# A change to a kernel

A Trainium2 kernel in raw Bass. Each change is traced through the code before it is run; then its result is given, and at the end why.

## The inputs

The reference program's inputs, by name, type and shape:

~~~text
x: float32 [8, 128, 512]
ctx_4096: float32 [8, 128, 512]
mask_1x1xSxS2_bk0: bool [1, 1, 128, 128]
mask_Bx1x4096_ff1: float32 [8, 1, 512]
g_xattn: float32 [2]
g_ffn: float32 [2]
L0_xattn_Wq: float32 [512, 4096]
L0_xattn_Wk: float32 [512, 1024]
L0_xattn_Wv: float32 [512, 1024]
L0_xattn_Wo: float32 [4096, 512]
L0_ffn_W_base: float32 [512, 512]
L0_ffn_b_base: float32 [512]
L0_ffn_lora_A: float32 [16, 8, 512]
L0_ffn_lora_B: float32 [16, 512, 8]
L0_ffn_router_W: float32 [16, 512]
L0_ffn_router_b: float32 [16]
L0_ffn_domain_prior: float32 [16]
L0_ffn_active: int32 [4]
L1_xattn_Wq: float32 [64, 128]
L1_xattn_bq: float32 [64]
L1_xattn_Wk: float32 [64, 128]
L1_xattn_bk: float32 [64]
L1_xattn_Wv: float32 [64, 128]
L1_xattn_bv: float32 [64]
L1_xattn_Wo: float32 [128, 64]
L1_xattn_bo: float32 [128]
L1_ffn_W_gate: float32 [512, 8]
L1_ffn_b_gate: float32 [8]
L1_ffn_W_e: float32 [8, 512, 512]
L1_ffn_b_e: float32 [8, 512]
~~~

## The kernel

This version passes the check below. Parts that the changes do not touch are left out, as marked.

~~~python
from contextlib import ExitStack
import concourse.bass as bass
from concourse import mybir
F32 = mybir.dt.float32
# ... lines 5 to 10 stand in the diff
P = 128
B = 8
D = 512
KT = D // P
N = B * P
KV = 8
G = 4
# ... lines 18 to 22 left out
ET, RANK = 16, 8
H1, DH = 8, 8
E1 = H1 * DH
# ... lines 26 to 37 stand in the diff
        ARENA = 212_000
        base = (nc.sbuf_base + 31) // 32 * 32
        stack.enter_context(nc.sbuf_tensor("arena", [P, ARENA // 4], F32, align_bytes=32))
        place = [base]
        def sb(name, shape, dt=F32):
            size = 4
            for n in shape[1:]:
                size *= n
            if dt is U8:
                size //= 4
            at = place[0]
            place[0] = at + (size + 31) // 32 * 32
            assert place[0] <= base + ARENA, (name, place[0] - base)
            return nc.alloc_sbuf_tensor_at(name, shape, dt, offset=at)
        def over(name, shape):
            at = place[0]
            raw = sb(name, shape)
            place[0] = at
            return raw
        X = sb("X", [P, B, D])
# ... lines 58 to 63 stand in the diff
        sin = sb("sin", [P, P])
        mask8 = sb("mask8", [P, P], U8)
        maskf = sb("maskf", [P, P])
        cap = sb("cap", [P, P])
        ones = sb("ones", [P, P])
        tanh_g = sb("tanh_g", [P, 4])
# ... lines 70 to 78 left out
        iota = sb("iota", [P, ET])
# ... lines 80 to 106 left out
        bg = sb("bg", [P, EX])
        lower = sb("lower", [P, EX, EX])
        at_1 = place[0]
# ... lines 110 to 120 left out
        at_2 = place[0]
# ... lines 122 to 134 left out
        place[0] = at_1
# ... lines 136 to 153 left out
        lg_n = sb("lg_n", [P, 2, ET])
        lg_sum = sb("lg_sum", [P, 2])
        lg_inv = sb("lg_inv", [P, 2])
# ... lines 157 to 171 stand in the diff
        m_full = sb("m_full", [P, 2, D])
        s_max = sb("s_max", [P, 2, 4])
        s_sub = sb("s_sub", [P, 2, D])
        p_w = sb("p_w", [P, 2, D])
        p_t = sb("p_t", [P, 2, D])
# ... lines 177 to 194 stand in the diff
        cap_ok, gates_ok = sem("cap_ok"), sem("gates_ok")
        stat_ok, aggr_ok, eps_ok, rstd_ok = sem("stat_ok"), sem("aggr_ok"), sem("eps_ok"), sem("rstd_ok")
        h_ok, ht_mm, hth_ok, htl_ok = sem("h_ok"), sem("ht_mm"), sem("hth_ok"), sem("htl_ok")
        cth_ok, ctl_ok = sem("cth_ok"), sem("ctl_ok")
        wkh_ok, wkl_ok, wvh_ok, wvl_ok = sem("wkh_ok"), sem("wkl_ok"), sem("wvh_ok"), sem("wvl_ok")
        wqh_ok, wql_ok, wo_hi_ok, wo_lo_ok = sem("wqh_ok"), sem("wql_ok"), sem("wo_hi_ok"), sem("wo_lo_ok")
        kp_mm, vp_mm, qp_mm, rot_ok, rope_ok, v_ok = sem("kp_mm"), sem("vp_mm"), sem("qp_mm"), sem("rot_ok"), sem("rope_ok"), sem("v_ok")
        s_mm, th_ok, ex_ok, e_ok = sem("s_mm"), sem("th_ok"), sem("ex_ok"), sem("e_ok")
        pv_mm, rec_ok, at_ok, at_mm = sem("pv_mm"), sem("rec_ok"), sem("at_ok"), sem("at_mm")
        ah_ok, al_ok, wo_mm, x1_ok = sem("ah_ok"), sem("al_ok"), sem("wo_mm"), sem("x1_ok")
        wb_in, ar_in, lb_in = sem("wb_in"), sem("ar_in"), sem("lb_in")
        wbh_ok, wbl_ok, bbg_ok = sem("wbh_ok"), sem("wbl_ok"), sem("bbg_ok")
        z_mm, lg_ok, lgm_ok, lge_ok = sem("z_mm"), sem("lg_ok"), sem("lgm_ok"), sem("lge_ok")
        lgs_ok, lgi_ok, al2_ok, zw_ok = sem("lgs_ok"), sem("lgi_ok"), sem("al2_ok"), sem("zw_ok")
        zt_mm, zt_ok, yb_mm, y_mm, tb_ok, x2_ok = sem("zt_mm"), sem("zt_ok"), sem("yb_mm"), sem("y_mm"), sem("tb_ok"), sem("x2_ok")
        ctxs_in = [sem("ctxs_in0"), sem("ctxs_in1")]
        maskb_in, kz_ok, va_ok = sem("maskb_in"), sem("kz_ok"), sem("va_ok")
        hc_ok, mm_ok, mf_ok = sem("hc_ok"), sem("mm_ok"), sem("mf_ok")
        pq_mm, pq_ev, cv_ok, kb_ok = sem("pq_mm"), sem("pq_ev"), sem("cv_ok"), sem("kb_ok")
        s2_mm, mx_ok, sb_ok, p_ok = sem("s2_mm"), sem("mx_ok"), sem("sb_ok"), sem("p_ok")
# ... lines 215 to 222 stand in the diff
        N_SMALL, N_LATE = 10, 12
        LAST = KV - 1
        PAIRS = KV // 2
        HALF = N // 2
        def heads(t):
            return t.rearrange("p (a c) -> p a c", a=4)
        def bcast(t, n):
            return t.unsqueeze(1).to_broadcast([t.shape[0], n, t.shape[-1]])
# ... lines 231 to 235 left out
        def _(sp):
            def load_wk(g):
                sp.dma_start(wk_raw[:, :, :], wk0.rearrange("(k p) (g n) -> g p k n", p=P, g=KV)[g]).then_inc(wk_in, 16)
# ... lines 239 to 266 left out
            for g in range(1, KV):
                sp.wait_ge(kp_mm, CREDIT + 2 * g)
                load_wk(g)
                if g % 2 == 0:
                    sp.wait_ge(vp_mm, CREDIT + 2 * g)
                    load_wv(g // 2)
                sp.wait_ge(wo_lo_ok, CREDIT + G * g)
                load_wo(g)
                sp.wait_ge(qp_mm, CREDIT + 8 * g)
                load_wq(g)
            sp.wait_ge(qp_mm, CREDIT + 8 * KV)
            sp.dma_start(wb_raw[:, :, :], wbase_t.rearrange("(k p) n -> p k n", p=P)).then_inc(wb_in, 16)
            sp.dma_start(ar_raw[:, :, 0:P], lora_a_t.rearrange("(k p) n -> p k n", p=P)).then_inc(ar_in, 16)
            sp.dma_start(ar_raw[:, :, P:ZR], router_t.rearrange("(k p) n -> p k n", p=P)).then_inc(ar_in, 16)
            sp.dma_start(lb[:, :], lora_b).then_inc(lb_in, 16)
            sp.dma_start(bb[:, :], bbase.unsqueeze(0).to_broadcast([P, D])).then_inc(lb_in, 16)
            sp.wait_ge(x1_ok, CREDIT + B * KV)
            def load_ctx(b, j):
                sp.dma_start(ctx_s[:, j, :], ctx[b]).then_inc(ctxs_in[j], 16)
            load_ctx(0, 0)
# ... lines 287 to 307 stand in the diff
        def _(gp):
            start_counts(gp, (ones_ok, eps_ok, rstd_ok, wkl_ok, wvl_ok, wql_ok, wo_lo_ok, rope_ok, wbl_ok, x2_ok, kz_ok,
                              va_ok, kb_ok, wel_ok))
            nc.gpsimd.memset(ln_eps[:, :], LN_EPS)
            nc.gpsimd.memset(minus_half[:, :], -0.5).then_inc(ones_ok, 1)
            nc.gpsimd.memset(ones[:, :], 1.0).then_inc(ones_ok, 1)
            nc.gpsimd.memset(v_ones[:, :, :, :], 1.0).then_inc(ones_ok, 1)
            gp.wait_ge(ones_ok, CREDIT + 3)
            def row_scale(n, b, j):
                gp.wait_ge(aggr_ok, CREDIT + B * n + b + 1)
                nc.gpsimd.tensor_tensor(var_eps[:, j:j + 1], mean_var[:, j, 1:2], ln_eps[:, :], ALU.add).then_inc(eps_ok, 1)
                nc.gpsimd.tensor_copy(mean[:, bass.ds(b, 1)], mean_var[:, j, 0:1])
                gp.wait_ge(eps_ok, CREDIT + B * n + b + 1)
                nc.gpsimd.tensor_tensor(rstd[:, bass.ds(b, 1)], var_eps[:, j:j + 1], minus_half[:, 0:1], ALU.pow).then_inc(rstd_ok, 1)
            def lo_part(dst, raw, hi, done):
                nc.gpsimd.tensor_tensor(dst, raw, hi.bitcast(F32), ALU.subtract).then_inc(done, 1)
# ... lines 324 to 335 left out
            def rope_sum(g, r):
# ... lines 337 to 339 left out
                else:
                    half, head = divmod(r - 2, G)
# ... lines 342 to 395 left out
            def keys(b, j):
                gp.wait_ge(mf_ok, CREDIT + b + 1)
                for grp in range(2):
                    gp.wait_ge(pq_ev, CREDIT + 4 * b + grp + 1)
                    for hd in range(4):
                        part = slice(32 * hd, 32 * hd + 32)
                        last = nc.gpsimd.tensor_tensor(
                            k_blk[part, j, grp, :, hd, :], heads(k_raw[part, grp, :]), heads(m_full[part, j, :]), ALU.mult)
                    last.then_inc(kb_ok, 1)
            gp.wait_ge(kz_ok, CREDIT + 1)
            gp.wait_ge(rstd_ok, CREDIT + 3 * B)
# ... lines 407 to 436 stand in the diff
                (ident[:, :], c_ident), (cos[:, :], c_cos), (sin[:, :], c_sin), (mask8[:, :], mask_tq),
                (gates[:, 0:2], g_xattn.unsqueeze(0).to_broadcast([P, 2])),
                (gates[:, 2:4], g_ffn.unsqueeze(0).to_broadcast([P, 2])),
# ... lines 440 to 442 left out
                (rb[:, :], router_b.unsqueeze(0).to_broadcast([P, ET])),
            ]
            assert len(small) == N_SMALL
# ... lines 446 to 452 stand in the diff
                ac.wait_ge(wk_in, 16 * g + 16)
                hi_part(wk_hi[:, :, :], wk_raw[:, :, :], wkh_ok)
# ... lines 455 to 499 left out
            def group(g, p, odd, last=False, first=False):
# ... lines 501 to 505 left out
                def weights(b):
                    bank = ps[:, 2 + b % 2, :]
# ... lines 508 to 590 left out
                batch(2 * i + 2, 0)
            batch(B - 1, 1, last=True)
# ... lines 593 to 635 stand in the diff
                ve.wait_ge(stat_ok, CREDIT + B * n + b + 1)
                ve.wait_ge(rstd_ok, CREDIT + B * n + b - 1)
                nc.vector.bn_aggr(mean_var[:, j, :], stats[:, j, :]).then_inc(aggr_ok, 1)
            def normalise(b, j, done, rows=h):
                nc.vector.tensor_scalar(rows[:, j, :], X[:, b, :], mean[:, bass.ds(b, 1)], rstd[:, bass.ds(b, 1)],
                                        ALU.subtract, ALU.mult).then_inc(done, 1)
            def ctx_lo(half):
                cols = slice(half * HALF, (half + 1) * HALF)
                for k in range(KT):
                    ve.wait_ge(cth_ok, CREDIT + KT * half + k + 1)
                    nc.vector.tensor_tensor(ct_lo[:, k, cols], q_t[:, k, cols], ct_hi[:, k, cols].bitcast(F32), ALU.subtract).then_inc(ctl_ok, 1)
            def first_rows_of(b):
                ve.wait_ge(rstd_ok, CREDIT + b + 1)
                if b >= 4:
                    ve.wait_ge(ht_mm, CREDIT + b - 3)
# ... lines 651 to 669 left out
            def rotate(g, r):
                bank = ps[:, r % 2, :]
# ... lines 672 to 725 left out
            def group(g, last=False):
# ... lines 727 to 731 left out
                def scale(b):
# ... lines 733 to 745 left out
                def add(b):
# ... lines 747 to 866 left out
            nc.vector.tensor_scalar(wo1g[:, :], wo1[:, :], tanh_g[0:E1, 1:2], None, ALU.mult).then_inc(wo1_ok, 1)
            nc.vector.tensor_scalar(bo1g[:, :], bo1_c[:, :], tanh_g[:, 1:2], None, ALU.mult).then_inc(wo1_ok, 1)
# ... lines 869 to 875 left out
            def output(b, j):
                ve.wait_ge(c2_mm, CREDIT + b + 1)
                ve.wait_ge(x3_ok, CREDIT + b - 1)
                nc.vector.scalar_tensor_tensor(t_c[:, j, :], ps[:, 2 + j, :], bo1g[:, 0:1], mask_bb[:, b, :],
# ... lines 880 to 886 stand in the diff
            output(2, 0)
            row_stats(3, 1, 1, x3_ok)
            final_rows(0, 0)
            for b in range(3, B + 3):
                if b < B:
                    output(b, b % 2)
                if b - 1 < B:
                    row_stats(3, b - 1, (b - 1) % 2, x3_ok)
# ... lines 895 to 935 stand in the diff
                    nc.tensor.matmul(dst, w_hi, x_hi, start=start and k == 0, stop=False)
                    nc.tensor.matmul(dst, w_hi, x_lo, start=False, stop=False)
                    last = nc.tensor.matmul(dst, w_lo, x_hi, start=False, stop=stop and k == n - 1)
                return last
            def turn_rows(n, b, j, bank, rows=h):
                pe.wait_ge(h_ok, CREDIT + B * n + b + 1)
                pe.wait_ge(htl_ok, CREDIT + B * n + b - 1)
                for k in range(KT):
                    last = nc.tensor.transpose(ps[:, bank, k * P:(k + 1) * P], rows[:, j, k * P:(k + 1) * P], ident[:, :])
                last.then_inc(ht_mm, 1)
# ... lines 946 to 987 left out
            def group(g, p, odd, last=False, first=False):
                def query_tile(q):
                    half, head = divmod(q, G)
# ... lines 991 to 1013 left out
                def weighted(b):
                    pe.wait_ge(e_ok, CREDIT + B * g + b + 1)
                    pe.wait_ge(at_ok, CREDIT + B * g + b)
                    for n in range(G):
                        at = (n % 2) * (P + 1)
# ... lines 1019 to 1125 left out
            def weighted(b, j, u):
# ... lines 1127 to 1131 left out
                for n in range(4):
                    head = 4 * grp + n
                    at = (patch * H1 + head) * VA
# ... lines 1135 to 1174 left out
            def output(b, j):
                pe.wait_ge(gelu_ok, CREDIT + b + 1)
                pe.wait_ge(tc_ok, CREDIT + b - 1)
                nc.tensor.matmul(ps[:, 2 + j, :], wo1g[:, :], o_t[:, b, :], start=True, stop=True).then_inc(c2_mm, 1)
            def row_tiles(b):
                return [(xt_hi[:, k, b * P:(b + 1) * P], xt_lo[:, k, b * P:(b + 1) * P]) for k in range(KT)]
            def gate(half):
                pe.wait_ge(htl_ok, CREDIT + 2 * B + 4 * half + 4)
# ... lines 1183 to 1221 stand in the diff
    phase = np.arange(P, dtype=np.float32)[None, :] * np.tile(inv_freq, 2)[:, None]
    sin = np.sin(phase)
    sin[P // 2:] *= -1.0
    aug = np.zeros((P, 3), np.float32)
    row = np.arange(P) % 32
    penalty = np.float32(1e9 * DH**0.5)
    aug[:, 0] = np.where(row == DH, penalty, 1.0)
# ... lines 1229 to 1236 stand in the diff
           L0_xattn_Wo, L0_ffn_W_base, L0_ffn_b_base, L0_ffn_lora_A, L0_ffn_lora_B, L0_ffn_router_W, L0_ffn_router_b,
           L0_ffn_domain_prior, L0_ffn_active, L1_xattn_Wq, L1_xattn_bq, L1_xattn_Wk, L1_xattn_bk, L1_xattn_Wv,
# ... lines 1239 to 1248 left out
    arrays = [
# ... lines 1250 to 1257 left out
        ("wq1p", pad_heads(np.asarray(L1_xattn_Wq).T)), ("bq1p", pad_heads(L1_xattn_bq).T),
        ("wk1p", pad_heads(np.asarray(L1_xattn_Wk).T)), ("bk1p", pad_heads(L1_xattn_bk).T),
# ... lines 1260 to 1266 stand in the diff
    for name, a in arrays:
        a = np.ascontiguousarray(a)
        feed["in_" + name] = a
        args.append(nc.dram_tensor("in_" + name, a.shape, mybir.dt.from_np(a.dtype), kind="ExternalInput").ap())
    args.append(nc.dram_tensor("out_x", (B, P, D), F32, kind="ExternalOutput").ap())
    flamingo_gated_two_layers(nc, *args)
    return run_bass_kernel_spmd(nc, [feed], core_ids=[0]).results[0]["out_x"]
~~~

## The check

Each version is built for the chip and then run in the instruction-level simulator with its race detector on. The run must end, and the outputs must be finite and agree with the reference within bounds. A version can fail by a data race, a semaphore race, a deadlock, NaN or inf, wrong values, a read of memory that it has not written, or a refusal by the build. The simulator fills memory that was never written with NaN and refuses most reads of bytes that still belong to an earlier tile.

## Change 1, to the kernel above

~~~diff
--- before.py
+++ after.py
@@ -5,6 +5,7 @@
 F32R = mybir.dt.float32r
 U8 = mybir.dt.uint8
 I32 = mybir.dt.int32
+U32 = mybir.dt.uint32
 ALU = mybir.AluOpType
 ACT = mybir.ActivationFunctionType
 AX = mybir.AxisListType
@@ -26,12 +27,16 @@
 VA = DH + 1
 PATCH = D // P
 EX = 8
+TOP = 2
+NT = (TOP * N + EX * (P - 1)) // P
+NC = NT + 1
+OWN, LENT = 3, 5
 CREDIT = 4
 INV_SQRT_DH = float(1.0 / DH**0.5)
 def flamingo_gated_two_layers(nc, x, ctx, ctx_t, mask_tq, mask_b, g_xattn, g_ffn, wq0, wk0, wv0, wo0,
                               wbase_t, bbase, lora_a_t, lora_b, router_t, router_b, prior, active,
                               wq1p, bq1p, wk1p, bk1p, wv1t, bv1, wo1t, bo1, wgate, bgate, we, be,
-                              c_ident, c_cos, c_sin, c_aug, c_iota, c_lower, out):
+                              c_ident, c_cos, c_sin, c_aug, c_iota, c_lower, c_route, out):
     with ExitStack() as stack:
         def sem(name):
             return stack.enter_context(nc.semaphore(name))
@@ -58,6 +63,7 @@
         at_xt = place[0]
         xt_hi = sb("xt_hi", [P, KT, N], F32R)
         xt_lo = sb("xt_lo", [P, KT, N], F32R)
+        at_h = place[0]
         h = sb("h", [P, 2, D])
         ident = sb("ident", [P, P])
         cos = sb("cos", [P, P])
@@ -157,15 +163,59 @@
         alpha = sb("alpha", [P, 2, ET])
         assert place[0] <= at_2
         place[0] = at_1
-        we_raw = sb("we_raw", [P, 2, KT, D])
-        we_hi = [sb(f"we_hi{j}", [P, KT, D], F32R) for j in range(2)]
-        we_lo = [sb(f"we_lo{j}", [P, KT, D], F32R) for j in range(2)]
-        t_d = sb("t_d", [P, 2, D])
-        r_d = sb("r_d", [P, 2, D])
-        assert place[0] <= at_2
-        place[0] = at_2
+        w_hi, w_raw, w_lo = [], [], []
+        for e in range(EX):
+            w_hi.append(sb(f"w_hi{e}", [P, KT, D], F32R))
+            w_raw.append(over(f"w_raw{e}", [P, KT, D]))
+            w_lo.append(sb(f"w_lo{e}", [P, KT, D], F32R))
+        place[0] = at_1
+        y_in = over("y_in", [P, B, TOP, D])
+        w_all = sb("w_all", [P, EX, 2, KT, D], F32R)
+        r_d = sb("r_d", [P, 3, D])
+        at_h2 = place[0]
+        h2 = sb("h2", [P, 2, D])
+        gl = sb("gl", [P, B, EX])
+        rank_a = sb("rank_a", [P, B, EX, EX])
+        rank_b = sb("rank_b", [P, B, EX, EX])
+        rank = sb("rank", [P, B, EX])
+        sel = sb("sel", [P, B, EX], F32R)
+        route = sb("route", [P, P + NC + 1 + B * TOP + 2 * NC])
+        tri_raw = over("tri_raw", [P, P])
+        tri = sb("tri", [P, P], F32R)
+        ones_r = sb("ones_r", [P, P], F32R)
+        n_e = sb("n_e", [P, EX])
+        t_e = sb("t_e", [P, EX])
+        t_before = sb("t_before", [P, EX])
+        t_upto = sb("t_upto", [P, EX])
+        slot = sb("slot", [P, B, EX])
+        slot2 = sb("slot2", [P, B * TOP])
+        above = sb("above", [P, B * TOP])
+        slot_lo = sb("slot_lo", [P, B * TOP])
+        of_tile = sb("of_tile", [P, NC])
+        of_tile_i = sb("of_tile_i", [P, NC], I32)
+        listed = sb("listed", [P, NC])
+        second = sb("second", [P, NC])
+        padding = sb("padding", [P, NC])
+        row_of = sb("row_of", [P, NC])
+        gather_i = sb("gather_i", [P, NC], U32)
+        scatter_i = sb("scatter_i", [P, NC], U32)
+        iota_lo, bounds = route[:, 0:P], route[:, P:P + NC + 1]
+        entry = route[:, P + NC + 1:P + NC + 1 + B * TOP]
+        spare = route[:, P + NC + 1 + B * TOP:P + 2 * NC + 1 + B * TOP]
+        tile_no = route[:, P + 2 * NC + 1 + B * TOP:P + 3 * NC + 1 + B * TOP]
+        place[0] = at_h
+        gx_hi = sb("gx_hi", [P, 2, KT, P], F32R)
+        place[0] = at_h2
+        gx_lo = sb("gx_lo", [P, 2, KT, P], F32R)
+        place[0] = at_xt
+        rows_in = sb("rows_in", [P, 3, D])
+        hot = sb("hot", [P, B * TOP, P], F32R)
+        tile_hot = sb("tile_hot", [P, B * TOP, NC], F32R)
+        of_rank = sb("of_rank", [P, B, TOP, EX])
+        be_b = sb("be_b", [P, EX, D])
+        assert place[0] <= at_xt + 8 * KT * N
+        place[0] = at_1 + 4 * OWN * 2 * KT * D + 7680
         ctx_s = sb("ctx_s", [P, 2, D])
-        mask_bb = sb("mask_bb", [P, B, D])
         q_pad = sb("q_pad", [P, 2, 2, D])
         k_raw = sb("k_raw", [P, 2, D])
         m_mul = sb("m_mul", [P, 2, D])
@@ -177,18 +227,17 @@
         v_aug = sb("v_aug", [P, 2, PATCH, H1, VA])
         o_inv = sb("o_inv", [P, 2, PATCH * H1])
         o_n = sb("o_n", [P, 2, PATCH * E1])
+        at_late = place[0]
+        mask_bb = sb("mask_bb", [P, B, D])
         o_t = sb("o_t", [E1, B, D])
         t_c = sb("t_c", [P, 2, D])
-        be_b = sb("be_b", [P, 2, D])
-        gl = sb("gl", [P, B, EX])
-        rank_a = sb("rank_a", [P, B, EX, EX])
-        rank_b = sb("rank_b", [P, B, EX, EX])
-        rank = sb("rank", [P, B, EX])
-        sel = sb("sel", [P, B, EX])
+        assert at_late >= at_1 + 4 * (OWN + 3) * 2 * KT * D and place[0] <= at_h2
         place[0] = at_xt
         k_blk = sb("k_blk", [P, 2, 2, PATCH, 4, P])
         assert place[0] <= at_xt + 8 * KT * N
         ps = stack.enter_context(nc.psum_tensor("ps", [P, 8, 512], F32))
+        h_rows = nc.dram_tensor("h_rows", (N, D), F32).ap()
+        y_rows = nc.dram_tensor("y_rows", (TOP * N + NC * P, D), F32).ap()
         consts_in, late_in, x_in, ctxt_in = sem("consts_in"), sem("late_in"), [sem(f"x_in{k}") for k in range(4)], [sem(f"ctxt_in{k}") for k in range(2)]
         wq_in, wk_in, wv_in, wo_in = sem("wq_in"), sem("wk_in"), sem("wv_in"), sem("wo_in")
         ones_ok, prep_v, prep_a, prep_mm = sem("ones_ok"), sem("prep_v"), sem("prep_a"), sem("prep_mm")
@@ -215,8 +264,14 @@
         wo1_ok, ot_mm, ot_ev = sem("wo1_ok"), sem("ot_mm"), sem("ot_ev")
         pt_mm, pt_ok, pv2_mm, oi_ok, on_ok = sem("pt_mm"), sem("pt_ok"), sem("pv2_mm"), sem("oi_ok"), sem("on_ok")
         gelu_ok, c2_mm, tc_ok, x3_ok = sem("gelu_ok"), sem("c2_mm"), sem("tc_ok"), sem("x3_ok")
-        we_in = [sem("we_in0"), sem("we_in1")]
-        be_in = [sem("be_in0"), sem("be_in1")]
+        we_in = [sem(f"we_in{e}") for e in range(EX)]
+        be_in, route_in, tri_in, tri_ok, hrow_out = sem("be_in"), sem("route_in"), sem("tri_in"), sem("tri_ok"), sem("hrow_out")
+        wel_v, tot_mm, pre_mm, slot_ok, hot_ok, list_mm = (sem("wel_v"), sem("tot_mm"), sem("pre_mm"), sem("slot_ok"), sem("hot_ok"),
+                                                           sem("list_mm"))
+        of_ok, gi_ok, si_ok = sem("of_ok"), sem("gi_ok"), sem("si_ok")
+        rows_ok, y_out, y_ok = ([sem(f"rows_ok{j}") for j in range(3)], [sem(f"y_out{j}") for j in range(3)],
+                                [sem(f"y_ok{j}") for j in range(KT)])
+        tr_mm, gh_ok, glo_ok, y0_ok = sem("tr_mm"), sem("gh_ok"), sem("glo_ok"), sem("y0_ok")
         weh_ok, wel_ok, gate_mm, gt_ok, gt_mm, sel_ok, rank_ok = (sem("weh_ok"), sem("wel_ok"), sem("gate_mm"), sem("gt_ok"), sem("gt_mm"),
                                                            sem("sel_ok"), sem("rank_ok"))
         y2_mm, td_ok, r_ok, x4_ok, out_done = sem("y2_mm"), sem("td_ok"), sem("r_ok"), sem("x4_ok"), sem("out_done")
@@ -287,21 +342,42 @@
             load_ctx(1, 1)
             for b in range(B):
                 sp.dma_start(mask_bb[:, b, :], mask_b[b, 0:1, :].to_broadcast([P, D])).then_inc(maskb_in, 16)
-            def load_expert(e, j):
-                sp.dma_start(we_raw[:, j, :, :], we[e].rearrange("(k p) n -> p k n", p=P)).then_inc(we_in[j], 16)
-                sp.dma_start(be_b[:, j, :], be[e].unsqueeze(0).to_broadcast([P, D])).then_inc(be_in[j], 16)
+            def load_expert(e):
+                sp.dma_start(w_raw[e][:, :, :], we[e].rearrange("(k p) n -> p k n", p=P)).then_inc(we_in[e], 16)
             sp.wait_ge(x2_ok, CREDIT + B)
-            load_expert(0, 0)
-            load_expert(1, 1)
+            for e in range(OWN):
+                load_expert(e)
             for b in range(2, B):
                 sp.wait_ge(pq_mm, CREDIT + 5 * (b - 1))
                 load_ctx(b, b % 2)
-            for e in range(2, EX):
-                sp.wait_ge(wel_ok, CREDIT + 4 * (e - 1))
-                sp.wait_ge(td_ok, CREDIT + B * (e - 1))
-                load_expert(e, e % 2)
+            sp.wait_ge(ot_mm, CREDIT + B)
+            for e in range(OWN, OWN + 3):
+                load_expert(e)
+            def keep_rows(b):
+                sp.wait_ge(h_ok, CREDIT + 2 * B + b + 1)
+                sp.dma_start(h_rows[b * P:(b + 1) * P, :], (h if b % 4 < 2 else h2)[:, b % 2, :]).then_inc(hrow_out, 16)
+            sp.wait_ge(ot_ev, CREDIT + B)
+            sp.dma_start(route[:, :], c_route[:, P:]).then_inc(route_in, 16)
+            sp.dma_start(tri_raw[:, :], c_route[:, 0:P]).then_inc(tri_in, 16)
+            for b in range(4):
+                keep_rows(b)
+            sp.wait_ge(c2_mm, CREDIT + B)
+            sp.wait_ge(x3_ok, CREDIT + B)
+            for e in range(OWN + 3, EX):
+                load_expert(e)
+            for b in range(4, B):
+                keep_rows(b)
+            sp.wait_ge(gate_mm, CREDIT + 2)
+            sp.dma_start(be_b[:, :, :], be.unsqueeze(0).to_broadcast([P, EX, D])).then_inc(be_in, 16)
+            yv = y_rows[0:TOP * N].rearrange("(k b p) d -> p b k d", k=TOP, b=B)
+            for j in range(3):
+                sp.wait_ge(y_out[j], 16 * ((NT - j + 2) // 3))
+            for q in range(KT):
+                for b in range(2 * q, 2 * q + 2):
+                    for k in range(TOP):
+                        sp.dma_start(y_in[:, b, k, :], yv[:, b, k, :]).then_inc(y_ok[q], 16)
             for b in range(B):
-                sp.wait_ge(x4_ok, CREDIT + B * (EX - 1) + 1 + b)
+                sp.wait_ge(x4_ok, CREDIT + b + 1)
                 sp.dma_start(out[b], X[:, b, :]).then_inc(out_done, 16)
             sp.wait_ge(out_done, 16 * B)
         @block.gpsimd
@@ -407,30 +483,42 @@
             with gp.Fori(0, B // 2) as i:
                 for j in range(2):
                     keys(2 * i + j, j)
-            def expert_lo(e, j, k):
+            def expert_lo(e, k):
                 gp.wait_ge(weh_ok, CREDIT + 4 * e + k + 1)
-                lo_part(we_lo[j][:, k, :], we_raw[:, j, k, :], we_hi[j][:, k, :], wel_ok)
+                lo_part(w_lo[e][:, k, :], w_raw[e][:, k, :], w_hi[e][:, k, :], wel_ok)
             def attended(b, j):
                 gp.wait_ge(tc_ok, CREDIT + b + 1)
                 nc.gpsimd.tensor_tensor(X[:, b, :], X[:, b, :], t_c[:, j, :], ALU.add).then_inc(x3_ok, 1)
-            for k in range(KT):
-                expert_lo(0, 0, k)
+            gp.wait_ge(ot_ev, CREDIT + B)
+            nc.gpsimd.memset(ones_r[:, :].bitcast(F32), 1.0).then_inc(kz_ok, 1)
             attended(0, 0)
-            with gp.Fori(0, (B - 2) // 2) as i:
-                attended(2 * i + 1, 1)
-                row_scale(3, 2 * i, 0)
-                attended(2 * i + 2, 0)
-                row_scale(3, 2 * i + 1, 1)
-            attended(B - 1, 1)
-            row_scale(3, B - 2, 0)
+            for b in range(1, B):
+                attended(b, b % 2)
+                row_scale(3, b - 1, (b - 1) % 2)
+                if b >= B - KT:
+                    expert_lo(OWN, b - B + KT)
             row_scale(3, B - 1, 1)
-            with gp.Fori(0, EX // 2 - 1) as i:
+            for e in range(OWN + 1, EX):
                 for k in range(KT):
-                    expert_lo(2 * i + 1, 1, k)
-                for k in range(KT):
-                    expert_lo(2 * i + 2, 0, k)
-            for k in range(KT):
-                expert_lo(EX - 1, 1, k)
+                    expert_lo(e, k)
+            def fetch_rows(i):
+                if i >= 3:
+                    gp.wait_ge(tr_mm, CREDIT + i - 2)
+                nc.gpsimd.indirect_dma_start(rows_in[:, i % 3, :], None, h_rows[:, :],
+                                             bass.IndirectOffsetOnAxis(gather_i[:, i:i + 1], 0)).then_inc(rows_ok[i % 3], 16)
+            def put_rows(i):
+                gp.wait_ge(r_ok, CREDIT + i + 1)
+                nc.gpsimd.indirect_dma_start(y_rows[:, :], bass.IndirectOffsetOnAxis(scatter_i[:, i:i + 1], 0),
+                                             r_d[:, i % 3, :], None).then_inc(y_out[i % 3], 16)
+            gp.wait_ge(hrow_out, 16 * B)
+            gp.wait_ge(gi_ok, CREDIT + 1)
+            for i in range(3):
+                fetch_rows(i)
+            gp.wait_ge(si_ok, CREDIT + 1)
+            for i in range(NT):
+                if i + 3 < NT:
+                    fetch_rows(i + 3)
+                put_rows(i)
         @block.scalar
         def _(ac):
             small = [
@@ -446,7 +534,7 @@
             for dst, src in small:
                 ac.dma_start(dst, src).then_inc(consts_in, 16)
             start_counts(ac, (ot_ev, prep_a, gates_ok, hth_ok, cth_ok, wkh_ok, wvh_ok, wqh_ok, wo_hi_ok, v_ok, th_ok, ex_ok, ah_ok, wbh_ok,
-                              lge_ok, zt_ok, pq_ev, p_ok, pt_ok, gelu_ok, weh_ok, r_ok, gt_ok))
+                              lge_ok, zt_ok, pq_ev, p_ok, pt_ok, gelu_ok, weh_ok, r_ok, gt_ok, gh_ok))
             def hi_part(dst, raw, done):
                 nc.scalar.activation(dst, raw, ACT.Copy).then_inc(done, 1)
             def wk_split(g):
@@ -593,43 +681,47 @@
             turned(B - 1, H1 - 1)
             out_turned(B - 1, 1)
             ac.wait_ge(ot_ev, CREDIT + B)
-            def expert_hi(e, j, k):
+            def expert_hi(e, k):
                 if k == 0:
-                    ac.wait_ge(we_in[j], 8 * (e - j) + 16)
-                    ac.wait_ge(y2_mm, CREDIT + B * (e - 1))
-                hi_part(we_hi[j][:, k, :], we_raw[:, j, k, :], weh_ok)
+                    ac.wait_ge(we_in[e], 16)
+                hi_part(w_hi[e][:, k, :], w_raw[e][:, k, :], weh_ok)
             for b in range(B):
                 nc.scalar.activation(o_t[:, b, :], o_t[:, b, :], ACT.Gelu).then_inc(gelu_ok, 1)
-                if b == 1:
-                    ac.wait_ge(we_in[0], 16)
-                if 1 <= b < 1 + KT:
-                    hi_part(we_hi[0][:, b - 1, :], we_raw[:, 0, b - 1, :], weh_ok)
-            with ac.Fori(0, B // 2) as i:
-                for j in range(2):
-                    ac.wait_ge(ht_mm, CREDIT + 2 * B + 2 * i + j + 1)
-                    nc.scalar.activation(xt_hi[:, :, bass.ds((2 * i + j) * P, P)], heads(ps[:, j, :]), ACT.Copy).then_inc(hth_ok, 1)
+                if b >= 2:
+                    expert_hi((b - 2) // KT, (b - 2) % KT)
+            for n in range(B - 2, KT * OWN):
+                expert_hi(n // KT, n % KT)
+            for b in range(B):
+                ac.wait_ge(ht_mm, CREDIT + 2 * B + b + 1)
+                nc.scalar.activation(xt_hi[:, :, b * P:(b + 1) * P], heads(ps[:, b % 2, :]), ACT.Copy).then_inc(hth_ok, 1)
+                for n in range(2 * b, min(2 * b + 2, 3 * KT)):
+                    expert_hi(OWN + n // KT, n % KT)
             for half in range(2):
                 ac.wait_ge(gate_mm, CREDIT + half + 1)
-                nc.scalar.activation(t_d[0:EX, half, :], ps[0:EX, 6 + half, :], ACT.Copy).then_inc(gt_ok, 1)
-            def expert(e, j, more):
-                for b in range(B):
-                    if more and b < KT:
-                        expert_hi(e + 1, 1 - j, b)
-                    if b == 0:
-                        ac.wait_ge(sel_ok, CREDIT + 1)
-                    ac.wait_ge(td_ok, CREDIT + B * e + b + 1)
-                    ac.wait_ge(x4_ok, CREDIT + B * e + b - 1)
-                    nc.scalar.activation(r_d[:, b % 2, :], t_d[:, b % 2, :], ACT.Relu, scale=sel[:, b, bass.ds(e, 1)]).then_inc(r_ok, 1)
-            with ac.Fori(0, EX // 2 - 1) as i:
-                for j in range(2):
-                    expert(2 * i + j, j, True)
-            expert(EX - 2, 0, True)
-            expert(EX - 1, 1, False)
+                nc.scalar.activation(r_d[0:EX, half, :], ps[0:EX, 6 + half, :], ACT.Copy).then_inc(gt_ok, 1)
+            for e in range(OWN + 3, EX):
+                for k in range(KT):
+                    expert_hi(e, k)
+            def rows_hi(i):
+                ac.wait_ge(tr_mm, CREDIT + i + 1)
+                ac.wait_ge(y2_mm, CREDIT + i - 1)
+                nc.scalar.activation(gx_hi[:, i % 2, :, :], heads(ps[:, i % 2, :]), ACT.Copy).then_inc(gh_ok, 1)
+            def relu(i):
+                ac.wait_ge(td_ok, CREDIT + i + 1)
+                if i >= 3:
+                    ac.wait_ge(y_out[i % 3], 16 * (i // 3))
+                nc.scalar.activation(r_d[:, i % 3, :], ps[:, 4 + i % 4, :], ACT.Relu, scale=1.0 / TOP).then_inc(r_ok, 1)
+            rows_hi(0)
+            for i in range(NT):
+                if i + 1 < NT:
+                    rows_hi(i + 1)
+                relu(i)
         @block.vector
         def _(ve):
             start_counts(ve, (wo1_ok, ctl_ok, prep_v, cap_ok, stat_ok, aggr_ok, h_ok, htl_ok, rot_ok, e_ok, rec_ok, at_ok, al_ok,
                               x1_ok, bbg_ok, lg_ok, lgm_ok, lgs_ok, lgi_ok, al2_ok, zw_ok, tb_ok, hc_ok, mm_ok, mf_ok,
-                              cv_ok, mx_ok, sb_ok, oi_ok, on_ok, tc_ok, x3_ok, sel_ok, rank_ok, td_ok, x4_ok))
+                              cv_ok, mx_ok, sb_ok, oi_ok, on_ok, tc_ok, x3_ok, sel_ok, rank_ok, td_ok, x4_ok, wel_v, tri_ok,
+                              slot_ok, hot_ok, of_ok, gi_ok, si_ok, glo_ok, y0_ok))
             def row_stats(n, b, j, ready, before=0):
                 ve.wait_ge(ready, 16 if n == 0 else CREDIT + before + b + 1)
                 nc.vector.bn_stats(stats[:, j, :], X[:, b, :]).then_inc(stat_ok, 1)
@@ -880,7 +972,14 @@
                                                ALU.add, ALU.mult).then_inc(tc_ok, 1)
             def final_rows(b, j):
                 ve.wait_ge(rstd_ok, CREDIT + B * 3 + b + 1)
-                normalise(b, j, h_ok)
+                if b >= 4:
+                    ve.wait_ge(ht_mm, CREDIT + 2 * B + b - 3)
+                    ve.wait_ge(hrow_out, 16 * 4)
+                normalise(b, j, h_ok, h if b % 4 < 2 else h2)
+            def expert_lo(n):
+                ve.wait_ge(weh_ok, CREDIT + n + 1)
+                e, k = divmod(n, KT)
+                nc.vector.tensor_tensor(w_lo[e][:, k, :], w_raw[e][:, k, :], w_hi[e][:, k, :].bitcast(F32), ALU.subtract).then_inc(wel_v, 1)
             output(0, 0)
             output(1, 1)
             row_stats(3, 0, 0, x3_ok)
@@ -895,41 +994,118 @@
                 if b - 2 < B:
                     final_rows(b - 2, b % 2)
                 turned(2, b - 3, (b - 3) % 2)
-            ve.wait_ge(gt_mm, CREDIT + 1)
-            nc.vector.tensor_tensor(gl[:, :, :], ps[:, 3, 0:B * EX].rearrange("p (b e) -> p b e", b=B), bcast(bg[:, :], B), ALU.add).then_inc(rank_ok, 1)
-            ve.wait_ge(rank_ok, CREDIT + 1)
-            other = gl[:, :, :].unsqueeze(2).to_broadcast([P, B, EX, EX])
-            mine = gl[:, :, :].unsqueeze(3).to_broadcast([P, B, EX, EX])
-            nc.vector.tensor_tensor(rank_a[:, :, :, :], other, mine, ALU.is_gt).then_inc(rank_ok, 1)
-            nc.vector.tensor_tensor(rank_b[:, :, :, :], other, mine, ALU.is_equal).then_inc(rank_ok, 1)
-            ve.wait_ge(rank_ok, CREDIT + 3)
-            nc.vector.tensor_tensor(rank_b[:, :, :, :], rank_b[:, :, :, :], lower[:, :, :].unsqueeze(1).to_broadcast([P, B, EX, EX]), ALU.mult).then_inc(rank_ok, 1)
-            ve.wait_ge(rank_ok, CREDIT + 4)
-            nc.vector.tensor_tensor(rank_a[:, :, :, :], rank_a[:, :, :, :], rank_b[:, :, :, :], ALU.add).then_inc(rank_ok, 1)
-            ve.wait_ge(rank_ok, CREDIT + 5)
-            nc.vector.tensor_reduce(rank[:, :, :], rank_a[:, :, :, :], AX.X, ALU.add).then_inc(rank_ok, 1)
-            ve.wait_ge(rank_ok, CREDIT + 6)
-            nc.vector.tensor_scalar(sel[:, :, :], rank[:, :, :], 1.5, 0.5, ALU.is_lt, ALU.mult).then_inc(sel_ok, 1)
-            def expert(e, j):
-                ve.wait_ge(be_in[j], 8 * (e - j) + 16)
-                def update(b):
-                    ve.wait_ge(r_ok, CREDIT + B * e + b + 1)
-                    nc.vector.scalar_tensor_tensor(X[:, b, :], r_d[:, b % 2, :], tanh_g[:, 3:4], X[:, b, :],
-                                                   ALU.mult, ALU.add).then_inc(x4_ok, 1)
-                for b in range(B):
-                    ve.wait_ge(y2_mm, CREDIT + B * e + b + 1)
-                    ve.wait_ge(r_ok, CREDIT + B * e + b - 1)
-                    nc.vector.tensor_tensor(t_d[:, b % 2, :], ps[:, 4 + b % 4, :], be_b[:, j, :], ALU.add).then_inc(td_ok, 1)
-                    if b >= 1:
-                        update(b - 1)
-                update(B - 1)
-            with ve.Fori(0, EX // 2) as i:
-                for j in range(2):
-                    expert(2 * i + j, j)
+                expert_lo(b - 3)
+            for n in range(B, KT * OWN):
+                expert_lo(n)
+            ve.wait_ge(tri_in, 16)
+            nc.vector.tensor_copy(tri[:, :], tri_raw[:, :]).then_inc(tri_ok, 1)
+            def choose(half):
+                at = slice(4 * half, 4 * half + 4)
+                done = CREDIT + 6 * half
+                ve.wait_ge(gt_mm, CREDIT + half + 1)
+                nc.vector.tensor_tensor(gl[:, at, :], ps[:, 3 + half, 0:4 * EX].rearrange("p (b e) -> p b e", b=4),
+                                        bcast(bg[:, :], 4), ALU.add).then_inc(rank_ok, 1)
+                ve.wait_ge(rank_ok, done + 1)
+                other = gl[:, at, :].unsqueeze(2).to_broadcast([P, 4, EX, EX])
+                mine = gl[:, at, :].unsqueeze(3).to_broadcast([P, 4, EX, EX])
+                nc.vector.tensor_tensor(rank_b[:, at, :, :], other, mine, ALU.is_equal).then_inc(rank_ok, 1)
+                nc.vector.tensor_tensor(rank_a[:, at, :, :], other, mine, ALU.is_gt).then_inc(rank_ok, 1)
+                ve.wait_ge(rank_ok, done + 2)
+                nc.vector.tensor_tensor(rank_b[:, at, :, :], rank_b[:, at, :, :], lower[:, :, :].unsqueeze(1).to_broadcast([P, 4, EX, EX]),
+                                        ALU.mult).then_inc(rank_ok, 1)
+                ve.wait_ge(rank_ok, done + 4)
+                nc.vector.tensor_tensor(rank_a[:, at, :, :], rank_a[:, at, :, :], rank_b[:, at, :, :], ALU.add).then_inc(rank_ok, 1)
+                ve.wait_ge(rank_ok, done + 5)
+                nc.vector.tensor_reduce(rank[:, at, :], rank_a[:, at, :, :], AX.X, ALU.add).then_inc(rank_ok, 1)
+                ve.wait_ge(rank_ok, done + 6)
+                nc.vector.tensor_scalar(sel[:, at, :], rank[:, at, :], TOP - 0.5, None, ALU.is_lt).then_inc(sel_ok, 1)
+            choose(0)
+            choose(1)
+            ve.wait_ge(route_in, 16)
+            by_rank = iota[:, 0:TOP].unsqueeze(1).unsqueeze(3).to_broadcast([P, B, TOP, EX])
+            nc.vector.tensor_tensor(of_rank[:, :, :, :], rank[:, :, :].unsqueeze(2).to_broadcast([P, B, TOP, EX]), by_rank,
+                                    ALU.is_equal).then_inc(slot_ok, 1)
+            ve.wait_ge(tot_mm, CREDIT + 1)
+            nc.vector.tensor_reduce(n_e[:, :], ps[:, 0, 0:64].rearrange("p (b e) -> p e b", b=B), AX.X, ALU.add).then_inc(slot_ok, 1)
+            ve.wait_ge(slot_ok, CREDIT + 2)
+            filled = rank_a[:, 0, :, :]
+            nc.vector.tensor_tensor(filled, n_e[:, :].unsqueeze(2).to_broadcast([P, EX, EX]),
+                                    bounds[:, 0:EX].unsqueeze(1).to_broadcast([P, EX, EX]), ALU.is_gt).then_inc(slot_ok, 1)
+            ve.wait_ge(slot_ok, CREDIT + 3)
+            nc.vector.tensor_reduce(t_e[:, :], filled, AX.X, ALU.add).then_inc(slot_ok, 1)
+            ve.wait_ge(slot_ok, CREDIT + 4)
+            earlier = rank_a[:, 1, :, :]
+            nc.vector.tensor_tensor(earlier, lower[:, :, :], t_e[:, :].unsqueeze(1).to_broadcast([P, EX, EX]), ALU.mult).then_inc(slot_ok, 1)
+            ve.wait_ge(slot_ok, CREDIT + 5)
+            nc.vector.tensor_reduce(t_before[:, :], earlier, AX.X, ALU.add).then_inc(slot_ok, 1)
+            ve.wait_ge(slot_ok, CREDIT + 6)
+            ve.wait_ge(pre_mm, CREDIT + 1)
+            nc.vector.scalar_tensor_tensor(slot[:, :, :], bcast(t_before[:, :], B), float(P),
+                                           ps[:, 2, 0:64].rearrange("p (b e) -> p b e", b=B), ALU.mult, ALU.add).then_inc(slot_ok, 1)
+            ve.wait_ge(slot_ok, CREDIT + 7)
+            nc.vector.tensor_tensor(of_rank[:, :, :, :], of_rank[:, :, :, :], slot[:, :, :].unsqueeze(2).to_broadcast([P, B, TOP, EX]),
+                                    ALU.mult).then_inc(slot_ok, 1)
+            ve.wait_ge(slot_ok, CREDIT + 8)
+            nc.vector.tensor_reduce(slot2[:, :].rearrange("p (b k) -> p b k", b=B), of_rank[:, :, :, :], AX.X, ALU.add).then_inc(slot_ok, 1)
+            ve.wait_ge(slot_ok, CREDIT + 9)
+            reached = r_d[:, 2, 0:B * TOP * (NC + 1)].rearrange("p (n r) -> p n r", n=B * TOP)
+            nc.vector.tensor_tensor(reached, slot2[:, :].unsqueeze(2).to_broadcast([P, B * TOP, NC + 1]), bcast(bounds, B * TOP),
+                                    ALU.is_ge).then_inc(slot_ok, 1)
+            ve.wait_ge(slot_ok, CREDIT + 10)
+            nc.vector.tensor_reduce(above[:, :], reached, AX.X, ALU.add).then_inc(slot_ok, 1)
+            ve.wait_ge(slot_ok, CREDIT + 11)
+            nc.vector.scalar_tensor_tensor(slot_lo[:, :], above[:, :], -float(P), slot2[:, :], ALU.mult, ALU.add).then_inc(slot_ok, 1)
+            nc.vector.tensor_tensor(reached[:, :, 0:NC], reached[:, :, 0:NC], reached[:, :, 1:NC + 1], ALU.subtract).then_inc(slot_ok, 1)
+            ve.wait_ge(slot_ok, CREDIT + 13)
+            nc.vector.tensor_tensor(tile_hot[:, :, :], reached[:, :, 0:NC], entry.unsqueeze(2).to_broadcast([P, B * TOP, NC]),
+                                    ALU.mult).then_inc(hot_ok, 1)
+            for n in range(KT):
+                at = slice(n * KT, (n + 1) * KT)
+                nc.vector.tensor_tensor(hot[:, at, :], bcast(iota_lo, KT), slot_lo[:, at].unsqueeze(2).to_broadcast([P, KT, P]),
+                                        ALU.is_equal).then_inc(hot_ok, 1)
+            ve.wait_ge(list_mm, CREDIT + 1)
+            nc.vector.tensor_scalar(second[:, :], ps[:, 3, 128:128 + NC], N + 0.5, -float(N), ALU.is_gt, ALU.mult).then_inc(slot_ok, 1)
+            nc.vector.tensor_scalar(padding[:, :], ps[:, 3, 128:128 + NC], 0.5, None, ALU.is_lt).then_inc(slot_ok, 1)
+            nc.vector.tensor_scalar(listed[:, :], ps[:, 3, 128:128 + NC], -1.0, None, ALU.add).then_inc(slot_ok, 1)
+            ve.wait_ge(slot_ok, CREDIT + 16)
+            nc.vector.tensor_tensor(row_of[:, :], listed[:, :], second[:, :], ALU.add).then_inc(slot_ok, 1)
+            ve.wait_ge(slot_ok, CREDIT + 17)
+            nc.vector.tensor_scalar(gather_i[:, :], row_of[:, :], 0.0, None, ALU.max).then_inc(gi_ok, 1)
+            nc.vector.tensor_tensor(padding[:, :], padding[:, :], spare, ALU.mult).then_inc(slot_ok, 1)
+            nc.vector.tensor_tensor(t_upto[:, :], t_before[:, :], t_e[:, :], ALU.add).then_inc(slot_ok, 1)
+            ve.wait_ge(slot_ok, CREDIT + 19)
+            nc.vector.tensor_tensor(scatter_i[:, :], padding[:, :], listed[:, :], ALU.add).then_inc(si_ok, 1)
+            passed = rank_a[:, 2:5, :, :].rearrange("p b e f -> p (b e) f")
+            nc.vector.tensor_tensor(passed, bcast(t_upto[:, :], NC), tile_no.unsqueeze(2).to_broadcast([P, NC, EX]), ALU.is_le).then_inc(slot_ok, 1)
+            ve.wait_ge(slot_ok, CREDIT + 20)
+            nc.vector.tensor_reduce(of_tile[:, :], passed, AX.X, ALU.add).then_inc(slot_ok, 1)
+            ve.wait_ge(slot_ok, CREDIT + 21)
+            nc.vector.tensor_scalar(of_tile_i[:, :], of_tile[:, :], EX - 1.0, None, ALU.min).then_inc(of_ok, 1)
+            ve.wait_ge(of_ok, CREDIT + 1)
+            ve.wait_ge(be_in, 16)
+            def rows_lo(i):
+                ve.wait_ge(gh_ok, CREDIT + i + 1)
+                nc.vector.tensor_tensor(gx_lo[:, i % 2, :, :], heads(ps[:, i % 2, :]), gx_hi[:, i % 2, :, :].bitcast(F32),
+                                        ALU.subtract).then_inc(glo_ok, 1)
+            def biased(i):
+                e = ve.value_load(of_tile_i[0:1, i:i + 1], min_val=0, max_val=EX - 1)
+                ve.wait_ge(y2_mm, CREDIT + i + 1)
+                bank = ps[:, 4 + i % 4, :]
+                nc.vector.tensor_tensor(bank, bank, be_b[:, bass.ds(e, 1), :], ALU.add).then_inc(td_ok, 1)
+            rows_lo(0)
+            for i in range(NT):
+                if i + 1 < NT:
+                    rows_lo(i + 1)
+                biased(i)
+            for b in range(B):
+                ve.wait_ge(y_ok[b // 2], 64)
+                nc.vector.scalar_tensor_tensor(X[:, b, :], y_in[:, b, 0, :], tanh_g[:, 3:4], X[:, b, :], ALU.mult, ALU.add).then_inc(y0_ok, 1)
+                ve.wait_ge(y0_ok, CREDIT + b + 1)
+                nc.vector.scalar_tensor_tensor(X[:, b, :], y_in[:, b, 1, :], tanh_g[:, 3:4], X[:, b, :], ALU.mult, ALU.add).then_inc(x4_ok, 1)
         @block.tensor
         def _(pe):
             start_counts(pe, (ot_mm, prep_mm, ht_mm, kp_mm, vp_mm, qp_mm, yb_mm, s_mm, pv_mm, at_mm, wo_mm, z_mm, zt_mm, y_mm, pq_mm, s2_mm,
-                              pt_mm, pv2_mm, c2_mm, gate_mm, gt_mm, y2_mm))
+                              pt_mm, pv2_mm, c2_mm, gate_mm, gt_mm, tot_mm, pre_mm, list_mm, tr_mm, y2_mm))
             def product(dst, pairs, start=True, stop=True):
                 n = len(pairs)
                 for k, (w_hi, w_lo, x_hi, x_lo) in enumerate(pairs):
@@ -1183,39 +1359,58 @@
                 cols = slice(half * HALF, (half + 1) * HALF)
                 product(ps[0:EX, 6 + half, :], [(wg_hi[:, k, :], wg_lo[:, k, :], xt_hi[:, k, cols], xt_lo[:, k, cols])
                                                 for k in range(KT)]).then_inc(gate_mm, 1)
-            def gate_rows():
-                for b in range(B):
-                    if b % 4 == 0:
-                        pe.wait_ge(gt_ok, CREDIT + b // 4 + 1)
-                    last = nc.tensor.transpose(ps[:, 3, b * EX:(b + 1) * EX], t_d[0:EX, b // 4, (b % 4) * P:(b % 4 + 1) * P], ident[0:EX, 0:EX])
+            def turn_last(b):
+                turn_rows(2, b, b % 2, b % 2, h if b % 4 < 2 else h2)
+            def gate_rows(half):
+                pe.wait_ge(gt_ok, CREDIT + half + 1)
+                for b in range(4 * half, 4 * half + 4):
+                    last = nc.tensor.transpose(ps[:, 3 + half, (b % 4) * EX:(b % 4 + 1) * EX], r_d[0:EX, half, (b % 4) * P:(b % 4 + 1) * P], ident[0:EX, 0:EX])
                 last.then_inc(gt_mm, 1)
-            def expert(e, j, b):
-                pe.wait_ge(td_ok, CREDIT + B * e + b - 3)
-                product(ps[:, 4 + b % 4, :], [(*row_tiles(b)[k], we_hi[j][:, k, :], we_lo[j][:, k, :]) for k in range(KT)]).then_inc(y2_mm, 1)
             pe.wait_ge(wo1_ok, CREDIT + 2)
             for b in range(3):
                 output(b, b % 2)
             for b in range(3, B + 2):
                 if b < B:
                     output(b, b % 2)
-                turn_rows(2, b - 3, (b - 3) % 2, (b - 3) % 2)
-            turn_rows(2, B - 1, 1, 1)
+                turn_last(b - 3)
+            turn_last(B - 1)
             gate(0)
             gate(1)
-            gate_rows()
-            pe.wait_ge(wel_ok, CREDIT + 4)
-            for b in range(B):
-                expert(0, 0, b)
-            with pe.Fori(0, EX // 2 - 1) as i:
-                pe.wait_ge(wel_ok, CREDIT + 8 * i + 8)
-                for b in range(B):
-                    expert(2 * i + 1, 1, b)
-                pe.wait_ge(wel_ok, CREDIT + 8 * i + 12)
-                for b in range(B):
-                    expert(2 * i + 2, 0, b)
-            pe.wait_ge(wel_ok, CREDIT + 4 * EX)
-            for b in range(B):
-                expert(EX - 1, 1, b)
+            gate_rows(0)
+            gate_rows(1)
+            pe.wait_ge(kz_ok, CREDIT + 2)
+            pe.wait_ge(tri_ok, CREDIT + 1)
+            pe.wait_ge(sel_ok, CREDIT + 2)
+            nc.tensor.matmul(ps[:, 0, 0:64], ones_r[:, :], sel[:, :, :], start=True, stop=True).then_inc(tot_mm, 1)
+            nc.tensor.matmul(ps[:, 2, 0:64], tri[:, :], sel[:, :, :], start=True, stop=False)
+            for b in range(1, B):
+                last = nc.tensor.matmul(ps[:, 2, b * EX:64], ones_r[:, :], sel[:, 0:B - b, :], start=False, stop=b == B - 1)
+            last.then_inc(pre_mm, 1)
+            for n in range(B * TOP):
+                if n % KT == 0:
+                    pe.wait_ge(hot_ok, CREDIT + n // KT + 2)
+                last = nc.tensor.matmul(ps[:, 3, 128:128 + NC], hot[:, n, :], tile_hot[:, n, :], start=n == 0, stop=n == B * TOP - 1)
+            last.then_inc(list_mm, 1)
+            def turn_in(i):
+                pe.wait_ge(rows_ok[i % 3], 16 * (i // 3) + 16)
+                pe.wait_ge(glo_ok, CREDIT + i - 1)
+                for k in range(KT):
+                    last = nc.tensor.transpose(ps[:, i % 2, k * P:(k + 1) * P], rows_in[:, i % 3, k * P:(k + 1) * P], ident[:, :])
+                last.then_inc(tr_mm, 1)
+            def expert(i):
+                e = pe.value_load(of_tile_i[0:1, i:i + 1], min_val=0, max_val=EX - 1)
+                pe.wait_ge(glo_ok, CREDIT + i + 1)
+                pe.wait_ge(r_ok, CREDIT + i - 3)
+                product(ps[:, 4 + i % 4, :], [(gx_hi[:, i % 2, k, :], gx_lo[:, i % 2, k, :], w_all[:, bass.ds(e, 1), 0, k, :],
+                                               w_all[:, bass.ds(e, 1), 1, k, :]) for k in range(KT)]).then_inc(y2_mm, 1)
+            turn_in(0)
+            pe.wait_ge(of_ok, CREDIT + 1)
+            pe.wait_ge(wel_v, CREDIT + KT * OWN)
+            pe.wait_ge(wel_ok, CREDIT + KT * LENT)
+            for i in range(NT):
+                if i + 1 < NT:
+                    turn_in(i + 1)
+                expert(i)
 def _constants():
     import numpy as np
     inv_freq = np.float32(1.0) / np.float32(10000.0) ** (np.arange(0, P, 2, dtype=np.float32) / np.float32(P))
@@ -1229,8 +1424,13 @@
     aug[:, 1] = np.where(row == DH, -penalty, 0.0)
     aug[:, 2] = row == DH
     lower = np.broadcast_to(np.tril(np.ones((EX, EX), np.float32), -1), (P, EX, EX))
+    tok = np.arange(B)[None, :, None] * P + np.arange(P)[:, None, None] + N * np.arange(TOP)[None, None, :] + 1
+    route = np.concatenate([
+        np.triu(np.ones((P, P)), 1), np.broadcast_to(np.arange(P) - P, (P, P)), np.broadcast_to(P * np.arange(NC + 1), (P, NC + 1)),
+        tok.reshape(P, B * TOP), TOP * N + 1 + np.arange(P)[:, None] + P * np.arange(NC)[None, :],
+        np.broadcast_to(np.arange(NC), (P, NC))], axis=1).astype(np.float32)
     return {
-        "ident": np.eye(P, dtype=np.float32), "cos": np.cos(phase).astype(np.float32), "sin": sin.astype(np.float32),
+        "route": route, "ident": np.eye(P, dtype=np.float32), "cos": np.cos(phase).astype(np.float32), "sin": sin.astype(np.float32),
         "aug": aug, "iota": np.broadcast_to(np.arange(ET, dtype=np.float32), (P, ET)), "lower": lower,
     }
 def kernel(x, ctx_4096, mask_1x1xSxS2_bk0, mask_Bx1x4096_ff1, g_xattn, g_ffn, L0_xattn_Wq, L0_xattn_Wk, L0_xattn_Wv,
@@ -1260,7 +1460,7 @@
         ("wv1t", np.asarray(L1_xattn_Wv).T), ("bv1", L1_xattn_bv), ("wo1t", np.asarray(L1_xattn_Wo).T), ("bo1", L1_xattn_bo),
         ("wgate", L1_ffn_W_gate), ("bgate", L1_ffn_b_gate), ("we", L1_ffn_W_e), ("be", L1_ffn_b_e),
         ("c_ident", c["ident"]), ("c_cos", c["cos"]), ("c_sin", c["sin"]), ("c_aug", c["aug"]), ("c_iota", c["iota"]),
-        ("c_lower", c["lower"]),
+        ("c_lower", c["lower"]), ("c_route", c["route"]),
     ]
     nc = bacc.Bacc("TRN2", target_bir_lowering=False, num_devices=1)
     feed, args = {}, []
~~~

### Trace

1. The hunks in order.
 - Constants: TOP=2, NT=(2048+8*127)//128=23, NC=24, OWN=3, LENT=5; new input `c_route`.
 - `at_h` mark before `h`.
 - Layout: eight experts `w_hi/w_raw/w_lo`, `w_all`, `y_in`, `r_d`, `h2`, routing tables, `gx_*`, `rows_in`, `hot`, `tile_hot`, `be_b`; `ctx_s` is re-based and `mask_bb` moves late.
 - DRAM `h_rows`, `y_rows`; new semaphores.
 - SP: expert loads, `keep_rows`, `y_in`, outputs.
 - Pool: `ones_r`, lo parts, gathers and scatters.
 - ACT: hi parts, gate copy into `r_d`, `rows_hi`, `relu`.
 - DVE: `choose`, slot arithmetic, `rows_lo`, `biased`, final sums.
 - PE: `turn_last`, counting products in banks 0, 2, 3, and 23 expert tiles in banks 4..7.
 - Host: the route table.

2. Bytes from at_1. `w_all` is 8*2*4*512*4=131072; `r_d` is 6144, so at_h2 is 137216. `ctx_s` starts at 49152+7680=56832. Then 4096+8192+5*4096+32+4096 = 36896 through `p_t`, plus 2304+256+2048, gives at_late=98336, and the assertion needs 98304. Adding `mask_bb` 16384, `o_t` 16384, `t_c` 4096 gives 135200 <= 137216. At at_xt: 6144+8192+1536+512+16384=32768, exactly 8*KT*N. Both assertions hold. The tail from at_h2 is 12224 bytes; the part before at_1 is partly left out, so the arena total cannot be formed.

3. Does the re-based `ctx_s` hit first-layer FFN buffers? They end at or below at_2, which the old assertion put at least 57344 past at_1; `ctx_s` begins at 56832. Their sizes are left out, so this stays undecided.

4. Aliases of the experts. `w_raw` is `over` the place that `w_lo` takes, so lo=raw-hi is in place, and [hi, lo] matches `w_all[:, e, 0/1]`. Experts 3..5 (49152..98304) load after `ot_mm` CREDIT+8, past all attention reads. Experts 6 and 7 cover `mask_bb` and `o_t`; the load waits `c2_mm` and `x3_ok` at CREDIT+8, which close the DVE read of the mask and the PE read of `o_t`.

5. Does the gate copy into `r_d` overwrite `t_c` (131104..135200) early? `gate(0)` follows `turn_last(7)`, which needs `h_ok`, `rstd_ok`, and so all eight `x3_ok`. Closed.

6. `h`/`h2`. b=0,1 use h, 2,3 h2, 4,5 h. `final_rows(4)` waits `ht_mm` 2B+1 and `hrow_out` 64. SP issues row copy 4 only after `h_ok` 2B+5, so 64 can only be the first four copies. `gx_hi` over h and `gx_lo` over h2 follow a gather, which follows `hrow_out` 128.

7. Could these waits form a cycle? Pool at b=4 runs `expert_lo(3,0)` and needs `weh_ok` 13. ACT gives it after `ht_mm` 2B+1, from `turn_last(0)`, which needs only `row_scale(3,0)` at Pool b=1. Pool at b=6 needs hi number 15, which ACT gives after `turn_last(1)`; that needs `row_scale(3,1)` at b=2. SP loads experts 3..5 before `keep_rows`, and 6 and 7 before `keep_rows(4)`. No cycle. ACT splits 0..5, 6..11, 12..23, 24..31 in order; DVE makes 12 lo parts and Pool 4+16=20, as PE awaits.

8. Ranks. In each half: gl 1, equal 2, greater 3, product 4, sum 5, reduce 6. Waits +2, +4, +5, +6 cover their reads; the second half starts at CREDIT+6. `sel` is 1.0 and `relu` scales by 0.5, giving the old value.

9. Slots. `tri`=triu(1) as the stationary operand gives an exclusive prefix over partitions; the seven shifted products add earlier batches. `start=True` clears bank 2 once. `filled` gives ceil(n_e/128). The increments of `slot_ok` are of_rank 1, n_e 2, filled 3, t_e 4, earlier 5, t_before 6, slot 7, product 8, slot2 9, reached 10, above 11, slot_lo and subtraction 12, 13, lists 14..16, row_of 17, padding 18, t_upto 19, passed 20, of_tile 21. Every wait matches. `slot_lo` is slot-128*(tile+1), in -128..-1, matching `arange-P`.

10. Lists. Entries run 1..2048. Entry 1025 gives listed 1024, second -1024, row 0. Padding gathers row 0 and scatters to 2049+p+128t-1, at most 5119 of 5120 rows. Indices are unique, which the Trainium skill's DMA page asks of a scatter. `hot_ok` reaches 5; PE waits 2..5. The list starts bank 3 after both gate reads.

11. Tile loop. Tile 0: gather, transposes into bank 0, hi, lo, product in bank 4, bias in place, relu to slot 0, scatter. `turn_in(2)` waits `glo_ok` CREDIT+1. `rows_hi(2)` waits `y2_mm` CREDIT+1. `expert(4)` waits `r_ok` CREDIT+1 before bank 4. `relu(3)` waits `y_out[0]` 16. Tile 11 repeats this: slot 2, bank 7, `y_out[2]` 48. Tile 22 uses slot 1 and bank 6. Final counts of `y_out` are 8, 8, 7; SP's (25, 24, 23)//3 gives the same. Each engine pair in a bank is ordered, as the Trainium skill's PSUM page requires. The bias add has one PSUM input.

12. First writers. `be_b` covers `xt_lo` and waits `gate_mm` 2. `rows_in`, `hot`, `of_rank` cover `xt_hi`, after `gt_mm`. `y_in` lies over experts 0 and 1, after all `y_out`. `y_ok[q]` gets four increments of 16, awaited as 64. All 2048 read rows of `y_rows` were scattered. Tile indices are clipped to 7, so unused tiles stay in bounds.

13. Operand shapes: `be_b[:, bass.ds(e, 1), :]` has an extra dim of 1 against a two-dim bank, and `sel[:, :, :]` is three-dim against 64 columns. Counts agree; whether the builder wants equal ranks is not shown. `ones_r` is memset through an F32 view; 1.0 is exact.

14. Weighing: no ordering or arithmetic fault was found. The riskiest new access is `r_d` and the late experts over attention buffers, closed by `x3_ok` and `c2_mm`. Remaining doubts are the hidden arena sizes and the rank-3 operands. The forecast is a pass.

Verdict before the run: it passes the check (chance of passing: 72 in 100).

### Result

The version read memory that it had not written, or went out of bounds.

~~~text
RuntimeError: Attempt to read data for sbuf tensor w_all_169 (id: 127) accessed memory that's potentially conflicting with
  - w_hi0_144 (line 56, 
~~~

## Trying a fix

The message, cut after "line 56, ", refuses a read of `w_all` because the bytes still belong to `w_hi0`; 144, 169 and id 127 only label tensors. `expert_hi` writes `w_hi[e]`, and both `expert_lo` functions write `w_lo[e]`. These are separate allocations over the 131072 bytes of `w_all`. PE then waits for `wel_v` and `wel_ok`, and `expert(i)` reads `w_all[:, bass.ds(e, 1), ...]`, a tensor through which nothing was ever written. The addresses match and the waits suffice, but ownership does not pass. The change's separate allocations beside `w_all` set this off; trace step 4 checked only addresses. As long as PE reads `w_all`, the final hi and lo writes must go through `w_all`. Making the lists views of it mends every producer at once and keeps the runtime selection. No other printed overlay is read under a name other than its last writer's.

~~~diff
--- before.py
+++ after.py
@@ -164,12 +164,13 @@
         assert place[0] <= at_2
         place[0] = at_1
-        w_hi, w_raw, w_lo = [], [], []
+        w_raw = []
         for e in range(EX):
-            w_hi.append(sb(f"w_hi{e}", [P, KT, D], F32R))
+            place[0] = at_1 + (2 * e + 1) * 4 * KT * D
             w_raw.append(over(f"w_raw{e}", [P, KT, D]))
-            w_lo.append(sb(f"w_lo{e}", [P, KT, D], F32R))
         place[0] = at_1
         y_in = over("y_in", [P, B, TOP, D])
         w_all = sb("w_all", [P, EX, 2, KT, D], F32R)
+        w_hi = [w_all[:, e, 0, :, :] for e in range(EX)]
+        w_lo = [w_all[:, e, 1, :, :] for e in range(EX)]
         r_d = sb("r_d", [P, 3, D])
         at_h2 = place[0]
~~~

Every hi and lo part is now written through `w_all`, so PE reads bytes owned by that tensor. Each `w_raw[e]` stays at offset (2e+1)*8192, exactly under its lo half, and each slice is read before its own replacement. Sizes, addresses and semaphore counts are unchanged. The remaining risks are ownership tracked more coarsely than bytes, since `w_all` also covers `ctx_s`, and a later fault in the tile loop or scatters that the stop had hidden. A pass is more likely than not. Chance of passing: 74 in 100.

The patched version passed the check.

The run confirms that hi and lo parts written through views of `w_all` satisfy the ownership check; the patched version was not run on a chip. Addresses, values and waits are unchanged, so this only quiets the check and gives nothing up. "trace step 4 checked only addresses" is false: it also checked the loads of the late experts against `ot_mm`, `c2_mm` and `x3_ok`.

## Why change 1 failed

The check's stated rule decides the case: most reads of bytes that still belong to an earlier tile are refused, even when address and order are right, and this read was refused. Before the change `we_hi[j]` and `we_lo[j]` were written and read under their own names. The failing code already shows a chip reading the intended, ordered data, since PE waits on `wel_v` and `wel_ok` (not run); the repair changes no data.

The trace in hindsight. Step 4 went wrong in what it concluded. It wrote that "[hi, lo] matches `w_all[:, e, 0/1]`" and took equal addresses as enough. It examined `w_raw` against `w_lo` and the loads against the attention buffers, but never asked who writes under the name `w_all`.

Step 12, headed "First writers", covered `be_b`, `rows_in`, `hot`, `of_rank` and `y_in` and left out `w_all`. Searching the diff for `w_all` gives three places: the `sb("w_all", ...)` line and the two operands in `expert(i)`. None of them is a write, and that is enough to forecast the refusal.

Step 14 called the late experts over attention buffers among the riskiest access. That concern is about order, and the waits close it. Its doubt about operands with an extra dimension is answered by the patched version, which keeps `be_b[:, bass.ds(e, 1), :]` and `sel[:, :, :]` as they stood and passes.

To carry over. When a change lays one tensor over others, check that the tensor being read is also the one through which its bytes were last written, directly or through a view of it; equal addresses and correct waits do not satisfy a simulator that tracks ownership by tensor.
